# A change to a kernel

A Trainium2 kernel in raw Bass. Each change is traced through the code before it is run; then its result is given, and at the end why.

## The inputs

From the reference program:

~~~python
kernel_name = 'mk_macaron_d2_jaxref_r8_e247c4'
~~~

The reference program's inputs, by name, type and shape:

~~~text
L0_attn_x: float32 [4, 1024, 128]
L0_attn_router_w: float32 [128, 4]
L0_attn_in_w: float32 [4, 128, 772]
L0_attn_conv_w: float32 [4, 512, 4]
L0_attn_conv_b: float32 [4, 512]
L0_attn_dt_bias: float32 [4, 4]
L0_attn_A_log: float32 [4, 4]
L0_attn_D_skip: float32 [4, 4]
L0_attn_norm_w: float32 [4, 256]
L0_attn_out_w: float32 [4, 256, 128]
L0_ffn_w1s: float32 [128, 512]
L0_ffn_w2s: float32 [128, 512]
L0_ffn_w3s: float32 [512, 128]
L0_ffn_W1: float32 [8, 128, 512]
L0_ffn_W2: float32 [8, 128, 512]
L0_ffn_W3: float32 [8, 512, 128]
L0_ffn_Wg: float32 [128, 8]
L1_attn_w_q: float32 [16, 128]
L1_attn_b_q: float32 [16]
L1_attn_w_k: float32 [16, 128]
L1_attn_b_k: float32 [16]
L1_ffn_W1: float32 [8, 128, 512]
L1_ffn_b1: float32 [8, 512]
L1_ffn_W2: float32 [8, 512, 128]
L1_ffn_b2: float32 [8, 128]
L1_ffn_Wg: float32 [128, 8]
L1_ffn_bg: float32 [8]
~~~

## The kernel

This version passes the check below. Parts that the changes do not touch are left out, as marked.

~~~python
import numpy as np
import concourse.bass as bass
from concourse import mybir
from contextlib import ExitStack
F32 = mybir.dt.float32
BF16 = mybir.dt.bfloat16
I32 = mybir.dt.int32
U32 = mybir.dt.uint32
ALU = mybir.AluOpType
ACT = mybir.ActivationFunctionType
AX = mybir.AxisListType
ds = bass.ds
STAGES = ("ffn0", "mamba", "ffn0", "ffn1", "attn", "ffn1")
P = 128
D = 128
BATCH, SEQ = 4, 1024
TOK = BATCH * SEQ
NT = TOK // P
# ... lines 19 to 24 left out
ME, MH = 4, 4
ZW, CW = 256, 512
HD = ZW // MH
MEH = ME * MH
NM = ME + MEH
# ... lines 30 to 32 left out
class Signal:
    def __init__(self, nc, ctx, name, unit=1, lead=LEAD):
        self.sem = ctx.enter_context(nc.semaphore(name))
        self.unit = unit
        self.base = self.lead = lead * unit
    def at(self, n):
        return n * self.unit + self.base
    def close(self, total):
        self.base += total * self.unit
# ... lines 42 to 67 left out
def bcast(ap, axis, n):
    shape = list(ap.shape)
    return ap.unsqueeze(axis).to_broadcast(shape[:axis] + [n] + shape[axis:])
# ... lines 71 to 120 left out
def normalised(k, back, router, nr, loads, keep_rows):
# ... lines 122 to 132 left out
    rows = k.xn_rows.rearrange("(p t) d -> p t d", t=NT)
    ps_t, ps_r = k.ps[:, 0:2, :], k.ps[:, 2:4, :]
    k.start()
    with nc.Block() as block:
# ... lines 137 to 173 left out
        def _(sp):
# ... lines 175 to 177 left out
            if keep_rows:
                for g in range(NG):
                    sp.wait_ge(xn_ready.sem, xn_ready.at(g + 1))
                    sp.dma_start(rows[:, g * GRP:(g + 1) * GRP, :], xn[:, g * GRP:(g + 1) * GRP, :]).then_inc(stored.sem, 16)
# ... lines 182 to 238 left out
def take_back(k, dve, g, top, back, returned):
    if not top:
        return
    V = k.nc.vector
# ... lines 243 to 249 left out
    for c in range(top):
        for j in range(GRP):
            t = g * GRP + j
            xt = k.x[:, t * D:(t + 1) * D]
            ins = V.scalar_tensor_tensor(xt, back[:, g, c, j, :], k.gate[:, c, t:t + 1], xt, ALU.mult, ALU.add)
# ... lines 255 to 266 left out
def route(k, top, slots, alone):
# ... lines 268 to 278 left out
    V = nc.vector
    k.start()
    with nc.Block() as block:
        @block.vector
        def _(dve):
            do = Chain(dve, own)
            logit, eq, sel = L3, r3[4], [r3[0], r3[1]]
            for c in range(top):
                do(V.tensor_reduce(k.best[:, c, :], logit, AX.X, ALU.max))
                do(V.tensor_tensor(eq, logit, bcast(k.best[:, c, :], 2, NE), ALU.is_equal))
                do(V.tensor_tensor(eq, eq, bcast(k.falling[:, :], 1, NT), ALU.mult))
                do(V.tensor_reduce(k.small[:, 0:NT], eq, AX.X, ALU.max))
                do(V.tensor_tensor(sel[c], eq, bcast(k.small[:, 0:NT], 2, NE), ALU.is_equal))
                if c + 1 < top:
                    do(V.scalar_tensor_tensor(r3[3], sel[c], -1e30, L3, ALU.mult, ALU.add))
# ... lines 294 to 317 left out
            do(V.tensor_tensor(e3[3], e3[2], bcast(k.e8[:, 2, :], 2, NT), ALU.add))
# ... lines 319 to 326 left out
            do(V.tensor_scalar(k.erow[:, 0:slots], k.iota[:, 0:slots], k.e8[:, 1, 1:2], None, ALU.is_ge))
            for e in range(2, NE):
                do(V.scalar_tensor_tensor(k.erow[:, 0:slots], k.iota[:, 0:slots], k.e8[:, 1, e:e + 1],
                                          k.erow[:, 0:slots], ALU.is_ge, ALU.add))
# ... lines 331 to 368 left out
    V = k.nc.vector
# ... lines 370 to 379 left out
    V, table, own = k.nc.vector, k.ps[:, 6, 0:2 * slots], k.place_own
    do = Chain(dve, own)
# ... lines 382 to 396 left out
def open_table(k, slots):
    k.nc.tensor.matmul(k.ps[:, 6, 0:2 * slots], k.ones_bf[:, :], k.zeros_bf[:, 0:2 * slots], start=True,
                       stop=False, skip_group_check=True)
def place_tensor(k, pe, n, r, slots):
    pe.wait_ge(k.onehot.sem, k.onehot.at(n + 1))
    for j in range(GRP):
        ins = k.nc.tensor.matmul(k.ps[:, 6, 0:2 * slots], k.oh_lane[:, r, j, :], k.oh_slot[:, r, j, 0:2 * slots],
                                 start=False, stop=False, skip_group_check=True)
# ... lines 405 to 410 left out
    h1, h2, py = k.ps[:, 0:2, :], k.ps[:, 2:4, :], k.ps[:, 4:6, :]
# ... lines 412 to 471 left out
def experts(k, top, slots):
# ... lines 473 to 480 left out
    ps_t, py = k.ps[:, 0:2, 0:P], k.ps[:, 6:8, 0:D]
# ... lines 482 to 496 left out
    with nc.Block() as block:
# ... lines 498 to 556 left out
        def _(act):
# ... lines 558 to 560 left out
            def rows(s, q, n):
# ... lines 562 to 575 left out
            def step(at, expert):
                if at(0) and top == 2:
                    weights(*at(0), expert(0))
                if at(0):
                    rows(*at(0))
# ... lines 581 to 587 left out
        def _(dve):
# ... lines 589 to 597 left out
            def bias(s, q, n, e):
                dve.wait_ge(up_done.sem, up_done.at(s + 1))
                V.tensor_tensor(k.hb[:, q, :].rearrange("p (b t) -> p b t", b=FB),
                                h1[:, q, :].rearrange("p (b t) -> p b t", b=FB),
                                bcast(k.b1[:, ds(e * FB, FB)], 2, P), ALU.add).then_inc(biased.sem, 1)
# ... lines 603 to 647 left out
def attend(k, w):
# ... lines 649 to 654 left out
    scored, masked, maxed, expd, turned, pt_ready, mixed, added = (
        k.counter(f"attn_{n}") for n in ("scored", "masked", "max_ready", "exp_done", "probs_turned",
                                        "probsT_ready", "mixed", "added"))
    own = k.counter("attn_vector_step")
    with ExitStack() as stack:
        S = k.scope(stack)
# ... lines 661 to 665 left out
        keep, fill = S("keep", [P, P]), S("fill", [P, P])
# ... lines 667 to 675 left out
        with nc.Block() as block:
            @block.gpsimd
            def _(pool):
                nc.gpsimd.affine_select(out=keep[:, :], in_=k.ones[:, :], compare_op=ALU.is_ge, fill=0.0, base=0,
                                        pattern=[[-1, P]], channel_multiplier=1).then_inc(w_turned.sem, 1)
                pool.wait_ge(w_turned.sem, w_turned.at(1))
                nc.gpsimd.tensor_scalar(fill[:, :], keep[:, :], -1.0, 10000.0 / SCALE, ALU.add, ALU.mult
# ... lines 683 to 705 left out
        with nc.Block() as block:
# ... lines 707 to 732 left out
                    pe.wait_ge(pt_ready.sem, pt_ready.at(n))
                    for c in range(q + 1):
                        ins = nc.tensor.transpose(ps_t[:, c * P:(c + 1) * P], probs[:, r, c * P:(c + 1) * P], k.ident[:, :])
                    ins.then_inc(turned.sem, 1)
                def mix(b, q):
                    n, r = b * QB + q, q % 2
                    pe.wait_ge(pt_ready.sem, pt_ready.at(n + 1))
                    pe.wait_ge(added.sem, added.at(n - 1))
                    for c in range(q + 1):
                        ins = nc.tensor.matmul(ps_o[:, r, :], pT[:, r, c * P:(c + 1) * P],
                                               v[:, ds(b * QB + c, 1), :].rearrange("p a d -> p (a d)"),
                                               start=(c == 0), stop=(c == q))
                    ins.then_inc(mixed.sem, 1)
                def step(at):
                    for stage, d in ((score, 0), (mix, -2), (turn, -1)):
                        if at(d):
                            stage(*at(d))
                weave(pe, BATCH, QB, 1, 2, step)
            @block.scalar
            def _(act):
                def exponential(b, q):
                    n, r, width = b * QB + q, q % 2, (q + 1) * P
                    act.wait_ge(maxed.sem, maxed.at(n + 1))
                    act.wait_ge(turned.sem, turned.at(n - 1))
                    act.wait_ge(added.sem, added.at(n - 1))
                    nc.scalar.activation(probs[:, r, 0:width], ps_s[r][:, 0:width], ACT.Exp, scale=SCALE,
                                         bias=nmax[:, r:r + 1], accum_out=total[:, r:r + 1]).then_inc(expd.sem, 1)
                def copy(b, q):
                    n, r, width = b * QB + q, q % 2, (q + 1) * P
                    act.wait_ge(turned.sem, turned.at(n + 1))
                    act.wait_ge(mixed.sem, mixed.at(n - 1))
                    nc.scalar.copy(pT[:, r, 0:width], ps_t[:, 0:width]).then_inc(pt_ready.sem, 1)
                def step(at):
                    for stage, d in ((exponential, 0), (copy, -1)):
                        if at(d):
                            stage(*at(d))
                weave(act, BATCH, QB, 1, 2, step)
            @block.vector
            def _(dve):
                V = nc.vector
                def maximum(b, q):
                    n, r = b * QB + q, q % 2
                    last = ps_s[r][:, q * P:(q + 1) * P]
                    dve.wait_ge(scored.sem, scored.at(n + 1))
                    V.tensor_tensor(last, last, keep[:, :], ALU.mult).then_inc(own.sem, 1)
                    dve.wait_ge(own.sem, own.at(n * 3 + 1))
                    V.tensor_tensor(last, last, fill[:, :], ALU.add).then_inc(own.sem, 1)
                    dve.wait_ge(own.sem, own.at(n * 3 + 2))
                    V.tensor_reduce(top[:, r:r + 1], ps_s[r][:, 0:(q + 1) * P], AX.X, ALU.max).then_inc(own.sem, 1)
                    dve.wait_ge(own.sem, own.at(n * 3 + 3))
                    dve.wait_ge(expd.sem, expd.at(n - 1))
                    V.tensor_scalar(nmax[:, r:r + 1], top[:, r:r + 1], -SCALE, None, ALU.mult).then_inc(maxed.sem, 1)
                def add(b, q):
                    n, r = b * QB + q, q % 2
                    dve.wait_ge(mixed.sem, mixed.at(n + 1))
                    V.reciprocal(inv[:, r:r + 1], total[:, r:r + 1]).then_inc(masked.sem, 1)
                    dve.wait_ge(masked.sem, masked.at(n + 1))
                    xt = k.x[:, ds(n * D, D)]
                    V.scalar_tensor_tensor(xt, ps_o[:, r, :], inv[:, r:r + 1], xt, ALU.mult, ALU.add
                                           ).then_inc(added.sem, 1)
                def step(at):
                    for stage, d in ((maximum, 0), (add, -2)):
                        if at(d):
                            stage(*at(d))
                weave(dve, BATCH, QB, 1, 2, step)
        n = BATCH * QB
        for s in (scored, masked, maxed, expd, turned, pt_ready, mixed, added, q_ready):
            s.close(n)
        own.close(3 * n)
        w_turned.close(2)
        w_ready.close(2)
        projected.close(2 * NG)
        qk_ready.close(2 * NG)
def mamba(k, w):
    nc = k.nc
    with ExitStack() as stack:
        S = k.scope(stack)
        m = Weights()
        m.win, m.wout, m.nw = S("win", [P, ME, ZW + CW + MH]), S("wout", [P, ME, 2, D]), S("nw", [P, ME * 2])
        m.cw, m.cb = S("cw", [P, ME * 4, TAPS]), S("cb", [P, ME * 4])
# ... lines 813 to 819 stand in the diff
        m.rows = S("rows", [P, NT * P], BF16)
        in_w = w["L0_attn_in_w"]
        loads = [
            (m.win[:, :, :], in_w.rearrange("e d n -> d e n")),
            (m.wout[:, :].rearrange("p e b d -> p (e b) d"), w["L0_attn_out_w"].rearrange("e (b p) d -> p (e b) d", p=P)),
            (m.nw[:, :], w["L0_attn_norm_w"].rearrange("e (b p) -> p (e b)", p=P)),
            (m.cw[:, :, :], w["L0_attn_conv_w"].rearrange("e (b p) k -> p (e b) k", p=P)),
            (m.cb[:, :], w["L0_attn_conv_b"].rearrange("e (b p) -> p (e b)", p=P)),
            (m.dtb[:, :], w["L0_attn_dt_bias"].rearrange("e h -> (e h)").unsqueeze(0).to_broadcast([P, MEH])),
            (m.aneg[:, :], w["L0_attn_A_log"].rearrange("e h -> (e h)").unsqueeze(0).to_broadcast([P, MEH])),
        ]
        by_side = w["L0_attn_D_skip"].rearrange("e (b s) -> s (e b)", s=2)
        for side in range(2):
            loads.append((m.dsk[side * HD:(side + 1) * HD, :], by_side[side].unsqueeze(0).to_broadcast([HD, ME * 2])))
        prepare(k, k.mw[:, :], NM, loads, False)
        with ExitStack() as inner:
            mamba_scalars(k, m, k.scope(inner))
        with ExitStack() as inner:
            mamba_units(k, m, k.scope(inner))
class Weights:
    pass
# ... lines 841 to 846 stand in the diff
    parts_ready, rows_turned, rows_copied = (k.counter(f"scalars_{n}") for n in ("parts_ready", "rows_turned", "rows_copied"))
    consts, own, to_act, acted, a_ready, summed = (
        k.counter(f"scalars_{n}") for n in ("constants", "vector_step", "to_scalar", "scalar_step", "a_ready", "summed"))
    lg = k.logits[:, 0:NT * NM].rearrange("p (t n) -> p t n", n=NM)
    by_head = lambda t: t[:, :].rearrange("p (t n) -> p t n", n=MEH)
    ps_acs, ps_tot = k.ps[:, 0, :], k.ps[:, 1, :]
    k.start()
    with nc.Block() as block:
        @block.gpsimd
        def _(pool):
            G = nc.gpsimd
            do = Chain(pool, consts)
# ... lines 859 to 869 stand in the diff
                pq = m.pickQ[:, :, :].rearrange("p e (h l) -> p e h l", h=MH)
                do(G.affine_select(out=pq, in_=pq, compare_op=ALU.not_equal, fill=1.0, base=-MEH * (3 + part),
                                   pattern=[[-MH, ME], [-1, MH], [0, P]], channel_multiplier=1))
        @block.vector
        def _(dve):
            V = nc.vector
            do = Chain(dve, own)
            def on_scalar(step):
# ... lines 878 to 884 stand in the diff
            do(V.scalar_tensor_tensor(av[:, :], v[:, :], -1.0, v[:, :], ALU.mult, ALU.max))
            on_scalar(3)
            do(V.tensor_reduce(sm[:, :], rout, AX.X, ALU.add))
            do(V.reciprocal(sm[:, :], sm[:, :]))
            do(V.tensor_tensor(rout, rout, bcast(sm[:, :], 2, ME), ALU.mult))
            do(V.tensor_scalar(av[:, :], u[:, :], 1.0, None, ALU.add))
            on_scalar(4)
            do(V.tensor_scalar(av[:, :], av[:, :], -1.0, None, ALU.add))
            do(V.tensor_scalar(z0[:, :], av[:, :], 0.0, None, ALU.is_equal))
            do(V.tensor_add(av[:, :], av[:, :], z0[:, :]))
            do(V.reciprocal(av[:, :], av[:, :]))
            do(V.tensor_mul(dt[:, :], dt[:, :], av[:, :]))
            do(V.tensor_add(dt[:, :], dt[:, :], z0[:, :]))
            do(V.tensor_mul(dt[:, :], dt[:, :], u[:, :]))
            do(V.scalar_tensor_tensor(dt[:, :], v[:, :], 0.0, dt[:, :], ALU.max, ALU.add))
            do(V.tensor_scalar(u[:, :], dt[:, :], 1e-19, None, ALU.max))
            V.scalar_tensor_tensor(by_head(v), by_head(dt), -1.0, bcast(m.aneg[:, :], 1, NT), ALU.mult, ALU.mult
                                   ).then_inc(a_ready.sem, 1)
            on_scalar(5)
            dve.wait_ge(summed.sem, summed.at(1))
            acs = dt
            do(V.tensor_copy(acs[:, :], ps_acs))
            do(V.tensor_sub(q[:, :], q[:, :], acs[:, :]))
            do(V.tensor_tensor(av[:, :], q[:, :], ps_tot, ALU.add))
            on_scalar(8)
            for t in (m.ea, m.cd):
                first = t[:, :].rearrange("p (b c n) -> p b c n", b=BATCH, n=MEH)[:, :, 0, :]
                do(V.memset(first, 0.0))
            for src, first in ((acs, 0), (q, 3)):
                for part in range(3):
                    out = parts[:, :, (first + part) * MEH:(first + part + 1) * MEH]
                    do(V.tensor_copy(out, by_head(src)))
                    if part < 2:
                        do(V.tensor_tensor(by_head(src), by_head(src), out, ALU.subtract))
            dve.sem_inc(parts_ready.sem, 1)
            do(V.tensor_scalar(m.cw[:, :, :], m.cw[:, :, :], 0.5, None, ALU.mult))
            do(V.tensor_scalar(m.cb[:, :], m.cb[:, :], 0.5, None, ALU.mult))
            do(V.tensor_scalar(m.rout[:, :], m.rout[:, :], 0.5, None, ALU.mult))
            for e in range(ME):
                for b in range(2):
                    do(V.tensor_scalar(m.wout[:, e, b, :], m.wout[:, e, b, :], m.nw[:, e * 2 + b:e * 2 + b + 1],
                                       None, ALU.mult))
# ... lines 927 to 933 stand in the diff
            act.wait_ge(to_act.sem, to_act.at(1))
            do(nc.scalar.activation(m.rout[:, :], m.rout[:, :], ACT.Exp))
            do(nc.scalar.activation(u[:, :], av[:, :], ACT.Exp, scale=-1.0))
            do(nc.scalar.activation(m.aneg[:, :], m.aneg[:, :], ACT.Exp))
            act.wait_ge(to_act.sem, to_act.at(2))
            do(nc.scalar.activation(dt[:, :], av[:, :], ACT.Ln))
            act.wait_ge(to_act.sem, to_act.at(3))
            do(nc.scalar.activation(q[:, :], u[:, :], ACT.Ln))
            act.wait_ge(to_act.sem, to_act.at(4))
            do(nc.scalar.activation(m.wst[:, :], av[:, :], ACT.Exp))
            do(nc.scalar.activation(m.ea[:, :], dt[:, :], ACT.Exp))
            do(nc.scalar.activation(m.cd[:, :], ps_tot, ACT.Exp))
            with act.Fori(0, NG // 2) as i:
                for r in range(2):
                    g = i * 2 + r
                    act.wait_ge(rows_turned.sem, rows_turned.at(g + 1))
                    nc.scalar.copy(m.rows[:, ds(g * GRP * P, GRP * P)], k.ps[:, 2 + r, :]).then_inc(rows_copied.sem, 1)
            act.wait_ge(rows_copied.sem, rows_copied.at(NG))
        @block.tensor
        def _(pe):
            pe.wait_ge(consts.sem, consts.at(1))
# ... lines 955 to 961 stand in the diff
                    g = i * 2 + r
                    pe.wait_ge(rows_copied.sem, rows_copied.at(g - 1))
                    k.settle(pe)
                    for j in range(GRP):
                        ins = nc.tensor.matmul(k.ps[:, 2 + r, j * P:(j + 1) * P],
                                               parts[:, ds(g * GRP + j, 1), :].rearrange("p a n -> p (a n)"),
                                               m.identb[:, :], start=True, stop=True)
                    ins.then_inc(rows_turned.sem, 1)
    parts_ready.close(1)
# ... lines 971 to 977 stand in the diff
    summed.close(1)
def mamba_units(k, m, S):
    nc = k.nc
    NJ = SEQ // P
    NP = BATCH * ME
    NU, NB = NP * NJ, CW // P
# ... lines 984 to 998 stand in the diff
    gown, init = k.counter("batch_gain_step"), k.counter("group_init")
    piece = k.ps[:, 0:2, :].rearrange("p b n -> p (b n)")
    bankZ, bankX, bankL, bankY, bankS, bankYT = (k.ps[:, i, :] for i in range(2, 8))
    bankCB, bankO = bankX[:, 3 * P:4 * P], bankYT[:, ZW:ZW + D]
    heads = lambda t: t.rearrange("p (h d) -> p h d", h=MH)
    third = k.xn[:, :, :].rearrange("p (b j) d -> p b (j d)", b=NB)
    def channels(pas, blk):
        return third[:, blk, :] if pas % 3 == 2 else xbc[:, pas % 3, blk, :]
    def inc(ins, sig):
        ins.then_inc(sig.sem, 1)
    def wait(eng, sig, n):
        if n > 0:
            eng.wait_ge(sig.sem, sig.at(n))
    def unit(u):
        pas, j = divmod(u, NJ)
        seq, e = divmod(pas, ME)
        return pas, e, j, seq * NJ + j
    def piece_of(t, lag):
        first = t - lag + PIECE
        n = first // 2
        return n if first % 2 == 0 and 0 <= n < NP * NB else None
    steps = range(-PIECE, NU + CLOSE + 1)
    ok = lambda u: 0 <= u < NU
    k.start()
    with nc.Block() as block:
        @block.tensor
        def _(pe):
            def project(n):
                pas, blk = divmod(n, NB)
                seq, e = divmod(pas, ME)
                wait(pe, a["conv"], n)
                for half in range(2):
                    ins = nc.tensor.matmul(piece[:, half * 512:(half + 1) * 512],
                                           m.win[:, e, ZW + blk * P:ZW + (blk + 1) * P],
                                           k.xnT[:, seq * SEQ + half * 512:seq * SEQ + (half + 1) * 512],
                                           start=True, stop=True)
                inc(ins, a["proj"])
            def z_unit(u):
                _, e, _, tile = unit(u)
                wait(pe, b["z_gate"], u)
                inc(nc.tensor.matmul(bankZ[:, 0:ZW], k.xnT[:, tile * P:(tile + 1) * P], m.win[:, e, 0:ZW],
                                     start=True, stop=True), b["z"])
            def open_unit(u):
                pas, e, j, tile = unit(u)
                cols = slice(j * P, (j + 1) * P)
# ... lines 1044 to 1050 stand in the diff
                    ins = nc.tensor.transpose(bankX[:, blk * P:(blk + 1) * P], channels(pas, blk)[:, cols], k.ident[:, :])
# ... lines 1052 to 1060 stand in the diff
                inc(ins, b["exponent"])
            def mix_unit(u):
                pas, e, j, _ = unit(u)
                r, cols = u % 2, slice(j * P, (j + 1) * P)
                wait(pe, b["XB"], u + 1)
                wait(pe, b["Xw"], u + 1)
                wait(pe, b["state"], u)
                inc(nc.tensor.matmul(bankS[:, 0:ZW], XB[:, r, ZW:ZW + P], Xw[:, r, :], start=True, stop=True), b["s"])
                wait(pe, b["t2"], u)
                nc.tensor.matmul(bankY[:, ZW:2 * ZW], channels(pas, 3)[:, cols], state[:, e, :], start=True, stop=True)
                for h in range(MH):
                    hd = slice(h * HD, (h + 1) * HD)
                    if h % 2 == 0:
                        blk = h // 2
                        nc.tensor.matmul(bankY[:, blk * P:(blk + 1) * P], channels(pas, blk)[:, cols],
                                         m.diagD[:, e * 2 + blk, :], start=True, stop=False, skip_group_check=True)
                    if h == 0:
                        wait(pe, b["M"], u + 1)
                    ins = nc.tensor.matmul(bankY[:, hd], M[:, r, h * P:(h + 1) * P], XB[:, r, hd], start=False, stop=True,
                                           skip_group_check=True)
                inc(ins, b["y"])
            def turn_unit(u):
                wait(pe, b["y2"], u + 1)
                wait(pe, b["added"], u)
                for blk in range(2):
                    ins = nc.tensor.transpose(bankYT[:, blk * P:(blk + 1) * P], y2[:, u % 8, blk * P:(blk + 1) * P],
                                              k.ident[:, :])
                inc(ins, b["yT_turned"])
            def out_unit(u):
                _, e, _, _ = unit(u)
                wait(pe, b["yT"], u + 1)
                for blk in range(2):
                    ins = nc.tensor.matmul(bankO, yT[:, u % 2, blk * P:(blk + 1) * P],
                                           m.wout[:, e, blk, :], start=(blk == 0), stop=(blk == 1))
                inc(ins, b["out"])
            wait(pe, init, 1)
            for t in steps:
                if ok(t + ZLEAD):
                    z_unit(t + ZLEAD)
                if ok(t + OPEN):
                    open_unit(t + OPEN)
                if ok(t - CLOSE):
                    turn_unit(t - CLOSE)
                if ok(t):
                    mix_unit(t)
                if ok(t - CLOSE):
                    out_unit(t - CLOSE)
                if piece_of(t, 0) is not None:
                    project(piece_of(t, 0))
        @block.scalar
        def _(act):
            A = nc.scalar
            def begin(n):
                e, blk = n // NB % ME, n % NB
                c = e * NB + blk
                wait(act, a["proj"], n + 1)
                wait(act, a["silu"], n - 1)
                inc(A.activation(cv[:, n % 2, :], piece[:, :], ACT.Identity, scale=m.cw[:, c, TAPS - 1:TAPS],
                                 bias=m.cb[:, c:c + 1]), a["started"])
            def tanh_piece(n):
                wait(act, a["conv"], n + 1)
                wait(act, a["silu"], n)
                inc(A.activation(th[:, :], cv[:, n % 2, :], ACT.Tanh), a["tanh"])
            def z_unit(u):
                wait(act, b["z"], u + 1)
                wait(act, b["y2"], u - 7)
                inc(A.activation(sz[:, u % 8, :], bankZ[:, 0:ZW], ACT.Tanh, scale=0.5), b["z_tanh"])
            def open_unit(u):
                r = u % 2
                wait(act, b["x_turned"], u + 1)
                wait(act, b["y"], u - 1)
                inc(A.copy(XB[:, r, :], bankX[:, 0:ZW + P]), b["XB"])
                wait(act, b["exponent"], u + 1)
                wait(act, b["M"], u - 1)
                inc(A.activation(L[:, r, :], bankL, ACT.Exp), b["L"])
            def square(u):
                wait(act, b["y2"], u + 1)
                wait(act, b["squared"], u)
                wait(act, gain_ready, u // GRP - 1)
                inc(A.activation(sq[:, :], y2[:, u % 8, :], ACT.Square, scale=0.5 * float(ZW) ** -0.5,
                                 accum_out=ss[:, u // GRP % 2, u % GRP:u % GRP + 1]), b["squared"])
            def close_unit(u):
                wait(act, b["yT_turned"], u + 1)
                wait(act, b["out"], u - 1)
                inc(A.copy(yT[:, u % 2, :], bankYT[:, 0:ZW]), b["yT"])
            A.activation(k.spare[:, 1:2], k.zero[:, 0:1], ACT.Exp)
            for t in steps:
                if piece_of(t, 1) is not None:
                    begin(piece_of(t, 1))
                if ok(t + ZLEAD):
                    z_unit(t + ZLEAD)
                if ok(t + OPEN):
                    open_unit(t + OPEN)
                if ok(t - CLOSE):
                    close_unit(t - CLOSE)
                if piece_of(t, 2) is not None:
                    tanh_piece(piece_of(t, 2))
                if ok(t - 1):
                    square(t - 1)
        @block.vector
        def _(dve):
            V = nc.vector
            def tap(n, i):
                e, blk = n // NB % ME, n % NB
                c = e * NB + blk
                if i == 0:
                    wait(dve, a["started"], n + 1)
                else:
                    wait(dve, tap_done, 2 * n + i)
                back = TAPS - 1 - i
                out = cv[:, n % 2, back:SEQ]
                inc(V.scalar_tensor_tensor(out, piece[:, 0:SEQ - back], m.cw[:, c, i:i + 1], out, ALU.mult, ALU.add),
                    tap_done if i < 2 else a["conv"])
            def twice_sigmoid(n):
                wait(dve, a["tanh"], n + 1)
                inc(V.tensor_scalar(th[:, :], th[:, :], 1.0, None, ALU.add), a["sigmoid"])
            def gate(u):
# ... lines 1178 to 1189 stand in the diff
                wait(dve, b["carried"], u + 1)
                wait(dve, b["y"], u + 1)
                inc(V.tensor_tensor(state[:, e, :], bankS[:, 0:ZW], carried[:, u % 2, :], ALU.add), b["state"])
            def decayed(u):
                _, e, _, tile = unit(u)
                c = tile * MEH + e * MH
                wait(dve, b["t2"], u)
                inc(V.tensor_tensor(heads(t1[:, :]), heads(bankY[:, ZW:2 * ZW]), bcast(m.ea[:, c:c + MH], 2, HD), ALU.mult),
                    t1_done)
            def summed(u):
                wait(dve, t1_done, u + 1)
                wait(dve, b["y2"], u - 1)
                inc(V.tensor_tensor(t2[:, u % 2, :], t1[:, :], bankY[:, 0:ZW], ALU.add), b["t2"])
            def add(u):
                _, _, _, tile = unit(u)
                wait(dve, b["out"], u + 1)
                wait(dve, gain_ready, u // GRP + 1)
                xt = k.x[:, tile * D:(tile + 1) * D]
                inc(V.scalar_tensor_tensor(xt, bankO, gain[:, u // GRP % 2, u % GRP:u % GRP + 1], xt, ALU.mult, ALU.add), b["added"])
            inc(V.memset(state[:, :, :], 0.0), init)
            wait(dve, init, 1)
            for t in steps:
                if piece_of(t, 2) is not None:
                    tap(piece_of(t, 2), 2)
# ... lines 1214 to 1219 stand in the diff
                if ok(t):
                    next_state(t)
                    decayed(t)
                if ok(t):
                    summed(t)
                if ok(t - CLOSE):
                    add(t - CLOSE)
                if piece_of(t, 1) is not None:
                    tap(piece_of(t, 1), 1)
                if piece_of(t, 2) is not None:
                    twice_sigmoid(piece_of(t, 2))
        @block.gpsimd
        def _(pool):
            G = nc.gpsimd
            def silu_piece(n):
                pas, blk = divmod(n, NB)
                wait(pool, a["sigmoid"], n + 1)
                wait(pool, b["y"], (pas - 2) * NJ)
                inc(G.tensor_tensor(channels(pas, blk), th[:, :], cv[:, n % 2, :], ALU.mult), a["silu"])
            def weigh(u):
                _, e, _, tile = unit(u)
                c, r = tile * MEH + e * MH, u % 2
                wait(pool, b["XB"], u + 1)
                wait(pool, b["s"], u - 1)
                inc(G.tensor_tensor(heads(Xw[:, r, :]), heads(XB[:, r, 0:ZW]), bcast(m.wst[:, c:c + MH], 2, HD), ALU.mult),
                    b["Xw"])
            def carry(u):
                _, e, _, tile = unit(u)
                c = tile * MEH + e * MH
                wait(pool, b["state"], u)
                inc(G.tensor_tensor(heads(carried[:, u % 2, :]), heads(state[:, e, :]), bcast(m.cd[:, c:c + MH], 2, HD),
                                    ALU.mult), b["carried"])
            def gated(u):
                wait(pool, b["t2"], u + 1)
                wait(pool, b["z_gate"], u + 1)
                wait(pool, b["yT_turned"], u - 7)
                wait(pool, b["squared"], u - 7)
                inc(G.tensor_tensor(y2[:, u % 8, :], t2[:, u % 2, :], sz[:, u % 8, :], ALU.mult), b["y2"])
            def normalise(n):
                r = n % 2
                _, e, _, tile = unit(n * GRP)
                rout = m.rout[:, :].rearrange("p (t e) -> p t e", e=ME)[:, tile:tile + GRP, e]
                wait(pool, b["squared"], (n + 1) * GRP)
                wait(pool, b["added"], (n - 1) * GRP)
                inc(G.tensor_tensor(rs[:, r, :], ss[:, r, :], k.eps[:, 0:GRP], ALU.add), gown)
                wait(pool, gown, n * 2 + 1)
                inc(G.tensor_tensor(rs[:, r, :], rs[:, r, :], k.minus_half[:, 0:GRP], ALU.pow), gown)
                wait(pool, gown, n * 2 + 2)
                inc(G.tensor_tensor(gain[:, r, :], rs[:, r, :], rout, ALU.mult), gain_ready)
            wait(pool, init, 1)
            for t in steps:
                if ok(t):
                    carry(t)
                if ok(t + OPEN):
                    weigh(t + OPEN)
                if ok(t):
                    gated(t)
                if t % GRP == 1 and 0 <= (t - 5) // GRP < NQ:
                    normalise((t - 5) // GRP)
                if piece_of(t, 3) is not None:
                    silu_piece(piece_of(t, 3))
    for s in a.values():
        s.close(NP * NB)
    for s in b.values():
        s.close(NU)
    tap_done.close(NP * NB * 2)
    t1_done.close(NU)
    gain_ready.close(NQ)
    gown.close(NQ * 2)
    init.close(1)
def setup(k, w):
    nc = k.nc
    k.counter("settled")
    loads, made, own = k.counter("setup_loads", 16), k.counter("setup_made"), k.counter("setup_step")
    S = k.sb
    k.x, k.xnT = S("x", [P, NT * D]), S("xnT", [P, TOK])
    k.xn = S("xn", [P, NT, D])
    k.stat, k.mv, k.rstd = S("stat", [P, 2, GRP, 6]), S("mv", [P, 2, GRP, 2]), S("rstd", [P, 2, GRP])
    k.logits = S("logits", [P, NT * NM])
    k.ident, k.ones, k.zero = S("ident", [P, P]), S("ones", [P, P]), S("zero", [P, 1])
    k.ones_bf, k.zeros_bf, k.before = S("ones_bf", [P, P], BF16), S("zeros_bf", [P, 2 * SLOTS2], BF16), S("before", [P, P], BF16)
# ... lines 1301 to 1315 left out
    k.ps = k.ctx.enter_context(nc.psum_tensor("ps", [P, 8, 512], F32))
    k.xn_rows = nc.dram_tensor("xn_rows", [TOK, D], F32, kind="Internal").ap()
# ... lines 1318 to 1327 left out
    with nc.Block() as block:
# ... lines 1329 to 1334 left out
        def _(pool):
            G = nc.gpsimd
            do = Chain(pool, made)
            do(G.memset(k.ones[:, :], 1.0))
            do(G.affine_select(out=k.ident[:, :], in_=k.ones[:, :], compare_op=ALU.is_equal, fill=0.0, base=0,
                               pattern=[[1, P]], channel_multiplier=-1))
            do(G.affine_select(out=k.before[:, :], in_=k.ones[:, :], compare_op=ALU.is_gt, fill=0.0, base=0,
                               pattern=[[1, P]], channel_multiplier=-1))
            do(G.memset(k.zero[:, :], 0.0))
            do(G.memset(k.minus_half[:, :], -0.5))
            do(G.memset(k.eps[:, :], EPS))
            do(G.iota(k.iota[:, :], pattern=[[1, P]], base=0, channel_multiplier=0, allow_small_or_imprecise_dtypes=True))
            do(G.tensor_copy(k.iota_bf[:, :], k.iota[:, :]))
            for top in (1, 2):
                do(G.iota(k.lane[:, top - 1:top], pattern=[[1, 1]], base=0, channel_multiplier=NT * top,
                          allow_small_or_imprecise_dtypes=True))
                do(G.iota(k.nobody[:, top - 1, :], pattern=[[P, SLOTS2]], base=TOK * top + 1, channel_multiplier=1,
                          allow_small_or_imprecise_dtypes=True))
            do(G.iota(k.tile_of[:, :], pattern=[[1, 2 * NT]], base=1, channel_multiplier=0, allow_small_or_imprecise_dtypes=True))
            do(G.iota(k.falling[:, :], pattern=[[-1, NE]], base=NE, channel_multiplier=0, allow_small_or_imprecise_dtypes=True))
# ... lines 1355 to 1395 left out
        S = k.scope(stack)
# ... lines 1397 to 1412 left out
def ffn1(k, w):
    nc = k.nc
    done = k.counter("router_biased")
    with ExitStack() as stack:
        S = k.scope(stack)
# ... lines 1418 to 1429 left out
        with nc.Block() as block:
            @block.vector
            def _(dve):
                l3 = k.logits[:, 0:NT * NE].rearrange("p (t e) -> p t e", e=NE)
                nc.vector.tensor_tensor(l3, l3, bcast(k.bg[:, :], 1, NT), ALU.add).then_inc(done.sem, 1)
# ... lines 1435 to 1459 left out
~~~

## The check

Each version is built for the chip and then run in the instruction-level simulator with its race detector on. The run must end, and the outputs must be finite and agree with the reference within bounds. A version can fail by a data race, a semaphore race, a deadlock, NaN or inf, wrong values, a read of memory that it has not written, or a refusal by the build. The simulator fills memory that was never written with NaN and refuses most reads of bytes that still belong to an earlier tile.

## Change 1, to the kernel above

~~~diff
--- before.py
+++ after.py
@@ -813,7 +813,6 @@
         m.dtb, m.aneg = (S(n, [P, MEH]) for n in ("dtb", "aneg"))
         m.dsk, m.diagD = S("dsk", [P, ME * 2]), S("diagD", [P, ME * 2, P])
         m.tri, m.identb = S("tri", [P, P]), S("identb", [P, P], BF16)
-        m.future = S("future", [P, MH, P], BF16)
         m.pickA, m.pickQ = S("pickA", [P, MEH, P], BF16), S("pickQ", [P, ME, MH * P], BF16)
         m.rout = S("rout", [P, NT * ME])
         m.wst, m.ea, m.cd, m.q = (S(n, [P, NT * MEH]) for n in ("wst", "ea", "cd", "q"))
@@ -841,6 +840,7 @@
 def mamba_scalars(k, m, S):
     nc = k.nc
     N = NT * MEH
+    QUADS = 6 * MEH
     v, av, u, dt, z0 = (S(n, [P, N]) for n in ("v", "av", "u", "dt", "z0"))
     q = m.q
     mx, sm, parts = S("mx", [P, NT]), S("sm", [P, NT]), S("parts", [P, NT, P], BF16)
@@ -859,11 +859,16 @@
             do(G.affine_select(out=m.tri[:, :], in_=k.ones[:, :], compare_op=ALU.is_ge, fill=0.0, base=0,
                                pattern=[[1, P]], channel_multiplier=-1))
             do(G.tensor_copy(m.identb[:, :], k.ident[:, :]))
-            do(G.memset(m.future[:, :, :], 0.0))
-            do(G.affine_select(out=m.future[:, :, :], in_=m.future[:, :, :], compare_op=ALU.is_ge, fill=-1e30,
-                               base=0, pattern=[[0, MH], [1, P]], channel_multiplier=-1))
             do(G.memset(m.pickA[:, :, :], 0.0))
             do(G.memset(m.pickQ[:, :, :], 0.0))
+            do(G.memset(parts[:, :, QUADS:], 1.0))
+            do(G.affine_select(out=parts[:, :, QUADS:], in_=parts[:, :, QUADS:], compare_op=ALU.is_ge, fill=0.0, base=0,
+                               pattern=[[0, NT], [-4, P - QUADS]], channel_multiplier=1))
+            do(G.affine_select(out=parts[:, :, QUADS:], in_=parts[:, :, QUADS:], compare_op=ALU.is_ge, fill=0.0, base=3,
+                               pattern=[[0, NT], [4, P - QUADS]], channel_multiplier=-1))
+            do(G.affine_select(out=m.pickQ[:, :, :].rearrange("p e (h l) -> p (e h) l", h=MH),
+                               in_=m.pickQ[:, :, :].rearrange("p e (h l) -> p (e h) l", h=MH), compare_op=ALU.is_ge,
+                               fill=-1e30, base=4 * QUADS, pattern=[[0, MEH], [1, P]], channel_multiplier=-4))
             for part in range(3):
                 do(G.affine_select(out=m.pickA[:, :, :], in_=m.pickA[:, :, :], compare_op=ALU.not_equal, fill=1.0,
                                    base=-MEH * part, pattern=[[-1, MEH], [0, P]], channel_multiplier=1))
@@ -878,7 +883,6 @@
                 dve.sem_inc(to_act.sem, 1)
                 dve.wait_ge(acted.sem, acted.at(step))
             rout = m.rout[:, :].rearrange("p (t e) -> p t e", e=ME)
-            do(V.memset(parts[:, :, :], 0.0))
             do(V.tensor_reduce(mx[:, :], lg[:, :, 0:ME], AX.X, ALU.max))
             do(V.tensor_tensor(rout, lg[:, :, 0:ME], bcast(mx[:, :], 2, ME), ALU.subtract))
             do(V.tensor_tensor(by_head(v), lg[:, :, ME:NM], bcast(m.dtb[:, :], 1, NT), ALU.add))
@@ -927,7 +931,7 @@
             for n in range(ME * 2):
                 do(V.tensor_scalar(m.diagD[:, n, :], k.ident[:, :], m.dsk[:, n:n + 1], None, ALU.mult))
             k.scalar_steps = do.n
-            dve.wait_ge(consts.sem, consts.at(12))
+            dve.wait_ge(consts.sem, consts.at(14))
         @block.scalar
         def _(act):
             do = Chain(act, acted)
@@ -955,7 +959,7 @@
             pe.wait_ge(a_ready.sem, a_ready.at(1))
             nc.tensor.matmul(ps_acs, m.tri[:, :], v[:, :], start=True, stop=True)
             nc.tensor.matmul(ps_tot, k.ones[:, :], v[:, :], start=True, stop=True).then_inc(summed.sem, 1)
-            pe.wait_ge(consts.sem, consts.at(2))
+            pe.wait_ge(consts.sem, consts.at(7))
             pe.wait_ge(parts_ready.sem, parts_ready.at(1))
             with pe.Fori(0, NG // 2) as i:
                 for r in range(2):
@@ -971,7 +975,7 @@
     rows_turned.close(NG)
     rows_copied.close(NG)
     own.close(k.scalar_steps)
-    consts.close(12)
+    consts.close(14)
     to_act.close(4)
     acted.close(8)
     a_ready.close(1)
@@ -984,15 +988,17 @@
     NQ = NU // GRP
     OPEN, ZLEAD, CLOSE = 1, 4, 6
     PIECE = 13
+    LARGE = 3e38
     cv, th = S("cv", [P, 2, SEQ]), S("th", [P, SEQ])
     xbc, sz = S("xbc", [P, 2, NB, SEQ]), S("sz", [P, 8, ZW])
     state, carried = S("state", [P, ME, ZW]), S("carried", [P, 2, ZW])
     XB, L, M, Xw = S("XB", [P, 2, ZW + P]), S("L", [P, 2, MH * P]), S("M", [P, 2, MH * P]), S("Xw", [P, 2, ZW])
     t1, t2, y2, yT, sq = S("t1", [P, ZW]), S("t2", [P, 2, ZW]), S("y2", [P, 8, ZW]), S("yT", [P, 2, ZW]), S("sq", [P, ZW])
+    past = S("past", [P, P])
     ss, rs, gain = S("ss", [P, 2, GRP]), S("rs", [P, 2, GRP]), S("gain", [P, 2, GRP])
     names = ("proj", "started", "conv", "tanh", "sigmoid", "silu")
     a = {n: k.counter(f"piece_{n}") for n in names}
-    names = ("z", "z_tanh", "z_gate", "x_turned", "cb", "exponent", "XB", "L", "M", "Xw", "y", "s", "carried", "state",
+    names = ("z", "z_tanh", "z_gate", "x_turned", "cb", "exponent", "XB", "masked", "L", "M", "Xw", "y", "s", "carried", "state",
              "t2", "y2", "squared", "yT_turned", "yT", "out", "added")
     b = {n: k.counter(f"unit_{n}") for n in names}
     tap_done, t1_done, gain_ready = k.counter("piece_tap"), k.counter("unit_t1"), k.counter("batch_gain")
@@ -1044,7 +1050,7 @@
                 if j == 0:
                     wait(pe, a["silu"], pas * NB + 4)
                 wait(pe, b["XB"], u)
-                wait(pe, b["M"], u)
+                wait(pe, b["masked"], u)
                 inc(nc.tensor.matmul(bankCB, channels(pas, 2)[:, cols], channels(pas, 3)[:, cols], start=True, stop=True),
                     b["cb"])
                 for blk in range(3):
@@ -1052,9 +1058,7 @@
                 inc(ins, b["x_turned"])
                 wait(pe, b["L"], u)
                 rows = m.rows[:, tile * P:(tile + 1) * P]
-                nc.tensor.matmul(bankL, m.identb[:, :], m.future[:, :, :].rearrange("p h l -> p (h l)"),
-                                 start=True, stop=False, skip_group_check=True)
-                nc.tensor.matmul(bankL, rows, m.pickQ[:, e, :], start=False, stop=False, skip_group_check=True)
+                nc.tensor.matmul(bankL, rows, m.pickQ[:, e, :], start=True, stop=False, skip_group_check=True)
                 for h in range(MH):
                     ins = nc.tensor.matmul(bankL[:, h * P:(h + 1) * P], m.pickA[:, e * MH + h, :], rows,
                                            start=False, stop=(h == MH - 1), skip_group_check=True)
@@ -1178,12 +1182,18 @@
                 wait(dve, b["z_tanh"], u + 1)
                 inc(V.scalar_tensor_tensor(sz[:, u % 8, :], sz[:, u % 8, :], 1.0, bankZ[:, 0:ZW], ALU.add, ALU.mult),
                     b["z_gate"])
+            def mask(u):
+                wait(dve, b["cb"], u + 1)
+                wait(dve, b["XB"], u + 1)
+                wait(dve, b["M"], u)
+                inc(V.tensor_tensor(past[:, :], bankCB, m.tri[:, :], ALU.mult), b["masked"])
             def matrices(u):
                 r = u % 2
                 wait(dve, b["L"], u + 1)
-                wait(dve, b["cb"], u + 1)
+                wait(dve, b["masked"], u + 1)
                 wait(dve, b["y"], u - 1)
-                inc(V.tensor_tensor(heads(M[:, r, :]), heads(L[:, r, :]), bcast(bankCB, 1, MH), ALU.mult), b["M"])
+                inc(V.scalar_tensor_tensor(heads(M[:, r, :]), heads(L[:, r, :]), LARGE, bcast(past[:, :], 1, MH),
+                                           ALU.min, ALU.mult), b["M"])
             def next_state(u):
                 _, e, _, _ = unit(u)
                 wait(dve, b["s"], u + 1)
@@ -1214,6 +1224,7 @@
                 if ok(t + ZLEAD):
                     gate(t + ZLEAD)
                 if ok(t + OPEN):
+                    mask(t + OPEN)
                     matrices(t + OPEN)
                 if piece_of(t, 1) is not None:
                     tap(piece_of(t, 1), 0)
~~~

### Trace

1. The hunks, in order.
- `m.future` (bf16, `[P, MH, P]`) is dropped.
- `QUADS = 6 * MEH` = 96.
- GpSimd chain `consts`: two `future` instructions go. A memset and two selects on `parts[:, :, 96:128]` and one select on `pickQ` come in.
- VectorE's `memset(parts, 0.0)` goes.
- VectorE's last wait: `consts.at(12)` becomes `consts.at(14)`.
- TensorE's wait before the `parts` matmuls: `consts.at(2)` becomes `consts.at(7)`.
- `consts.close(14)`.
- New `LARGE`, tile `past` `[128, 128]` fp32, counter `masked`.
- `open_unit` on TensorE waits `b["masked"]` instead of `b["M"]`.
- The `future` matmul into `bankL` goes; the `pickQ` matmul takes `start=True`.
- New `mask(u)` reads `bankCB` and `m.tri`, writes `past`; `matrices` reads `past` with a `min` against `LARGE`.
- `mask` is called just before `matrices`.

2. Does the `consts` count add up? New order: `tri` 1, `identb` 2, `pickA` memset 3, `pickQ` memset 4, `parts` memset 5, `parts` selects 6 and 7, `pickQ` select 8, three parts times two selects 9 to 14. Total 14, equal to the wait and to `close(14)`. The old order gave 2+2+2+6 = 12, the old constant. `consts.at(7)` is met exactly when the last `parts` select completes, and it covers `identb`. The body of `Chain` is left out; its use as `do = Chain(pool, consts)` with 12 counted steps fits one increment per step.

3. Is every column of `parts` written before TensorE reads it? VectorE writes `parts[:, :, (first + part) * MEH:(first + part + 1) * MEH]` for first+part = 0 to 5: columns 0 to 95. GpSimd writes 96 to 127. The matmul stands behind `consts.at(7)` and `parts_ready.at(1)`. The two writers touch disjoint columns, so the removed memset leaves no gap and no shared byte. `own.close(k.scalar_steps)` takes its count from `do.n`.

4. Values of the new columns, n = column − 96 in 0..31, token p. First select keeps where p − 4n ≥ 0; second where 3 + 4n − p ≥ 0. So the value is 1 where p // 4 = n: p = 0 gives n = 0, p = 70 gives n = 17, p = 127 gives n = 31. After the matmul with `identb`, `rows[96 + n, s]` = 1 for s // 4 = n, exact in bf16.

5. The `pickQ` select: expression 384 + l − 4p, filled with −1e30 where negative. For p ≤ 96 it is never negative, so rows 0 to 96 stay 0. For p = 96 + n it fills l < 4n. The later selects put 1.0 at p = 16·(3 + part) + 4e + h, that is 48 to 95, and keep the rest. Hence `rows.T @ pickQ[:, e, :]` adds −1e30 at (s, l) where l < 4·(s // 4). `pickA` is 0 on rows 48 to 127, so the new rows add nothing to the four head matmuls.

6. What remains unmasked? Entries with 4·(s // 4) ≤ l < s, up to three steps into the future, for example s = 7, l = 4, 5, 6. The exponent there is `q[s] + acs[l]`, with q = ln dt − acs, so ln dt[s] + acs[l] − acs[s]. `v` = −dt · exp(A_log) is negative, so acs falls along the tile and acs[l] − acs[s] is positive: a sum of one to three terms dt · exp(A_log). Before the change these entries took −1e30. fp32 exp passes the largest finite value above about 88.7. A three-term sum reaches that once dt · exp(A_log) averages about 30 for any of 16 heads and 4096 tokens. The drawn values of `A_log`, `dt_bias` and the projection are left out. If reached, `A.activation(L[:, r, :], bankL, ACT.Exp)` writes inf into `L`. `min(L, 3e38)` in `matrices` comes one instruction later: it makes M = 3e38 · 0 = 0, since `past` = CB · `tri` and `tri[s, l]` is 1 only for l − s ≥ 0. M is then right, but the inf has already stood in `L`. The clamp itself shows that overflow there is expected.

7. `bankL` flags. The `pickQ` matmul has `start=True`, 128 partitions and 512 columns: the whole bank. The Trainium skill, "PSUM — Partial Sum Buffer", states that such a matmul clears the written-bits over the bank, overwrites, and sets the bits of its columns. The four `start=False` matmuls then add. `wait(pe, b["L"], u)` still stands ahead, so ScalarE's previous read has finished.

8. Bank X (bank 3) holds the transposes in columns 0 to 383 and `bankCB` in 384 to 511. Three engines use it. The same page says any two engines in one bank and quadrant collide, reads included.
- TensorE at unit u waits XB ≥ u and masked ≥ u: ScalarE's copy and VectorE's `mask` of unit u − 1 are complete. `mask` is now the only VectorE reader of this bank.
- ScalarE's copy waits `x_turned` u + 1, raised by the last transpose; matmuls complete in program order by the Trainium skill, "TensorE: Matmul & The Clock Gate".
- `mask(u)` waits cb u + 1 and XB u + 1, so it starts after the transposes and after the copy.
For u = 0 the waits on 0 are skipped; u = 64 needs masked ≥ 64; u = 127 needs masked ≥ 127. No overlap is left.

9. `past`, one buffer. `mask(u)` waits M ≥ u, so `matrices(u − 1)` has read it. `matrices(u)` waits masked ≥ u + 1. `m.tri` was written at consts 1, under VectorE's `consts.at(14)` in the earlier block. `masked` is in `names`, so `s.close(NU)` closes it at 128.

10. What went with TensorE's `b["M"]` wait? `mix_unit` still waits M u + 1 before reading `M`. ScalarE's write of `L[:, r]` waits M u − 1, which is `matrices(u − 2)`, the last reader of slot r. The write of `M[:, r]` waits y u − 1. These hold on their own lines.

11. A cycle? At step t, `mask(t + 1)` needs XB t + 2. ScalarE's `open_unit(t + 1)` gives it after x_turned t + 2 and y ≥ t. TensorE gives x_turned t + 2 after masked ≥ t + 1, from VectorE's step t − 1, and y ≥ t earlier, in `mix_unit(t − 1)` at its own step t − 1. `matrices(t + 1)` already needed L t + 2, which ScalarE issues after that copy, so the added wait points to earlier work only.

12. Operands. `mask` takes one PSUM input and one SBUF input, fp32, partition 0. `matrices` takes two SBUF inputs from partition 0 and an immediate 3e38, below the fp32 maximum of 3.4e38. The GpSimd selects touch SBUF only. Space: 1024 bytes per partition freed, 512 added.

13. Weighing. Counts, coverage of `parts`, bank flags and ordering all close on printed lines; the riskiest new access, `mask` reading `bankCB`, is closed by `wait(dve, b["XB"], u + 1)`. The one open fault is step 6: positive exponents now reach Exp unmasked, and the clamp acts only after `L` is written. It does not depend on the schedule, only on the size of dt · exp(A_log) in the drawn inputs. The forecast is an inf in `L` on the way; with small inputs the version would pass.

Verdict before the run: it produces NaN or inf (chance of passing: 45 in 100).

### Result

The version passed the check. It also gave the right result on a Trainium2 chip.

## Why change 1 passed

A near version failed with a data race:

~~~text
PsumBankConflict: PSUM bank conflict (core 0): DVE READ(ps) and the earlier PE WRITE(ps) both use PSUM bank 3, partitions 0-31, and nothing orders them: the earlier instruction is PE instruction #916 and engine DVE is only synchronized with PE instructions through #913.
Prior Instruction I-3377 :  PE Matmult out=[dt.float32@ps_set+1792:[[4096, 128], [1, 128]]] in=[dt.float32@ident_set:[[128, 128], [1, 128]], dt.float32@xbc_5_set+2048:[[8192, 128], [1, 128]]] start_tensor_calc=True stop_tensor_calc=True is_transpose=True tile_size=(128, 128) tile_position=(0, 0)  update:S[unit_x_turned]++1
[cut]
~~~

From that version to this one:

~~~diff
--- before.py
+++ after.py
@@ -1185,4 +1185,5 @@
             def mask(u):
                 wait(dve, b["cb"], u + 1)
+                wait(dve, b["XB"], u + 1)
                 wait(dve, b["M"], u)
                 inc(V.tensor_tensor(past[:, :], bankCB, m.tri[:, :], ALU.mult), b["masked"])
~~~

The riskiest access is `mask` reading `bankCB`, columns 384 to 511 of PSUM bank 3. TensorE raises `b["cb"]` and then writes three transposes into columns 0 to 383 of that bank. ScalarE then copies those columns out.

The rule comes from the Trainium skill, "PSUM — Partial Sum Buffer": two engines in one bank and quadrant collide even on disjoint columns, reads included. The message agrees. I-3377 writes `ps_set+1792` = 3·512 + 256, the third transpose, which raises `unit_x_turned`. VectorE was synchronized only through #913. That is three instructions before #916, which fits the `bankCB` matmul. The reader is `mask`, the only VectorE instruction of this block that touches bank 3.

`wait(dve, b["XB"], u + 1)` closes this. The copy waits `x_turned` u + 1, so `mask` follows both the transposes and the copy. Before the change, `matrices` read `bankCB` behind `wait(dve, b["L"], u + 1)`, raised by an activation that waits on `b["exponent"]`, which TensorE raises after the transposes. The near version on a chip: not run.

The future entries left unmasked, at most three steps ahead, are zeroed by `m.tri` in `past`. `ALU.min` against `LARGE` turns an inf in `L` into 3e38 · 0 = 0. The passing version contains this path.

The trace in hindsight. Steps 6 and 13 went wrong. Step 6 said "The clamp itself shows that overflow there is expected", and step 13 called it "the one open fault".

One thing was assumed without checking: that the inputs reach an exponent of 88.7. Step 6 itself admitted that the drawn values are left out, so the verdict rested on unseen numbers.

The printed code closed the matter for M only, and step 6 had already written "M is then right". `matrices` is the only reader of `L`. It applies `ALU.min` before `ALU.mult` by `past`, which is 0 for l < s, so M is 0 in those entries. The threshold "about 30" also omitted the added ln dt[s].

The counts in steps 2 to 5 and 12 recount correctly. Step 8 named the deciding wait for bank 3.

To carry over. When a PSUM read moves into a new, earlier instruction, check that its waits cover every other engine's access to that bank, not only the producer of its columns. When an exp may overflow, follow the value through every reader: a `min` ahead of a multiply by an exact zero closes the path to the outputs, but the inf has already stood in the tile that the exp writes.
